# A change to a kernel

A Trainium2 kernel in raw Bass. Each change is traced through the code before it is run; then its result is given, and at the end why.

## The inputs

The reference program's inputs, by name, type and shape:

~~~text
x: float32 [2500, 256]
src: int32 [40000]
dst: int32 [40000]
edge_type_8: int32 [40000]
L0_gnn_W1: float32 [8, 256, 256]
L0_gnn_self_w1: float32 [256, 256]
L0_gnn_b1: float32 [256]
L0_gnn_W2: float32 [8, 256, 256]
L0_gnn_self_w2: float32 [256, 256]
L0_gnn_b2: float32 [256]
L0_ffn_gate_w: float32 [256, 8]
L0_ffn_gate_b: float32 [8]
L0_ffn_w1: float32 [8, 256, 1024]
L0_ffn_b1: float32 [8, 1024]
L0_ffn_w2: float32 [8, 1024, 256]
L0_ffn_b2: float32 [8, 256]
~~~

## The kernel

This version passes the check below. Parts that the changes do not touch are left out, as marked.

~~~python
from contextlib import ExitStack
import numpy as np
import concourse.bass as bass
from concourse import mybir
F32 = mybir.dt.float32
R32 = mybir.dt.float32r
I32 = mybir.dt.int32
U32 = mybir.dt.uint32
ALU = mybir.AluOpType
ACT = mybir.ActivationFunctionType
AX = mybir.AxisListType
N, D, R, E = 2500, 256, 8, 40000
P = 125
NK = N // P
H = D // 128
ROW = 2 * D + 2
TERMS = R + 1
CHUNKS = E // P
GROUP_CHUNKS = 16
GROUPS = CHUNKS // GROUP_CHUNKS
WIN = 16
KEYS = R * WIN
GROUP_WIN = 152
WINDOW_PASSES = -(-N // WIN)
NPAD = ((WINDOW_PASSES - 1) * WIN + GROUP_WIN + 127) // 128 * 128
EDGE_TILE, EDGE_TILES = 80, 4
RING = 16
HOTS = 8
OFFSETS = 8
SUMS = 4
STAGE = 8
STAGES = GROUP_CHUNKS // STAGE
SPAN = GROUP_WIN * R * H
POOL_ROWS = (3, 11, 19)
SUMMED_CREDIT = RING + 1
ADDED_CREDIT = SUMMED_CREDIT + 1
W_STEPS = R * H * H
SELF_BLOCKS = 5
SELF_COLS = N // SELF_BLOCKS
EPS = 1e-5
EXPERTS, FF = 8, 1024
FT = FF // 128
CAP = -(-5 * N // (4 * EXPERTS))
SLOT_TILE, SLOT_TILES = 98, 4
SLOTS = SLOT_TILE * SLOT_TILES
# ... lines 46 to 48 left out
GNN_AT = B2_AT + EXPERTS * H
BIASES = GNN_AT + 2 * H
NO_ROW = 8192
FLT_MAX = 3.4028234663852886e38
NAN_INF_TO = 10000.0
def w_steps_after(u):
    first, slots = 1, GROUP_CHUNKS - 3
    done = lambda v: min(W_STEPS, max(0, (v - first) * W_STEPS // slots))
    return range(done(u), done(u + 1))
def build(nc, io, out):
    with ExitStack() as ctx:
        def sb(name, shape, dt=F32):
            return ctx.enter_context(nc.sbuf_tensor(name, shape, dt))
        def sem(name):
            return ctx.enter_context(nc.semaphore(name))
        table = [nc.dram_tensor(f"table{l}", (N, D), F32, kind="Internal").ap() for l in range(2)]
        disp = nc.dram_tensor("dispatched", (EXPERTS * SLOTS, ROW), F32, kind="Internal").ap()
        rows = sb("rows", [P, NK, ROW])
        f_rows, x_rows = rows[:, :, 0:D], rows[:, :, D:2 * D]
# ... lines 68 to 79 left out
        stage = sb("stage", [P, STAGES, STAGE], U32)
        ident = sb("ident", [128, 128])
        tri = sb("tri", [P, P])
        ones = sb("ones", [1, 128])
        empty_rows = sb("empty_rows", [128, 2, ROW])
        zeros = empty_rows[:, 0, 0:2 * D]
        key_iota_i = sb("key_iota_i", [P, KEYS], I32)
# ... lines 87 to 89 left out
        bias_rows = sb("bias_rows", [BIASES, 128])
        bias_cols = sb("bias_cols", [128, BIASES])
        stats = sb("stats", [P, NK, 6])
        ln = sb("ln", [P, 8, NK])
        gate_w = sb("gate_w", [128, H, EXPERTS])
        gate_b = sb("gate_b", [P, EXPERTS])
        lg = sb("lg", [P, 4, NK, EXPERTS])
        picked = sb("picked", [P, EXPERTS, NK])
        counts = sb("counts", [P, EXPERTS, NK])
        tok = sb("tok", [P, 12, NK])
# ... lines 100 to 106 left out
        def in_turn(stack, name, shape, dt=F32):
            return stack.enter_context(nc.sbuf_tensor(name, shape, dt))
# ... lines 109 to 126 left out
        with nc.sbuf_tensor("mid_full", [128, FT, SLOTS], F32) as mid_full:
            pass
        mid_lo = sb("mid_lo", [128, FT, SLOTS], R32)
        def first_weights(w):
            return w[:, 0:2048].rearrange("p (h f) -> p h f", h=H)
        def second_weights(w):
            return w[:, 2048:4096].rearrange("p (t d) -> p t d", t=FT)
        bank = [ctx.enter_context(nc.psum_tensor(f"bank{i}", [128, 512], F32)) for i in range(8)]
        chunk_sum = [bank[4 + i][:, 0:H * KEYS].rearrange("p (h k) -> p h k", h=H) for i in range(SUMS)]
        edges_in, gate_in, bias_in = sem("edges_in"), sem("gate_in"), sem("bias_in")
# ... lines 137 to 144 left out
        var_ready, std_ready = sem("var_ready"), sem("std_ready")
        rows_ready = sem("rows_ready")
        rows_ready_p = sem("rows_ready_p")
        norm_ready = sem("norm_ready")
        turned, turned_used = sem("turned"), sem("turned_used")
        passes_ready = sem("passes_ready")
        disp_empty, disp_in, over_out = sem("disp_empty"), sem("disp_in"), sem("over_out")
        L = []
# ... lines 153 to 158 left out
                w_added=s("w_added"), self_done=s("self_done"), self_out=s("self_out"), cols_in=s("cols_in"),
                complete=s("complete"), relu=s("relu"), back=s("back"), back_a=s("back_a"), back_v=s("back_v"),
                claimed=s("claimed")))
        logits_done, scores_ready, exps_ready = sem("logits_done"), sem("scores_ready"), sem("exps_ready")
        totals_ready, before_ready = sem("totals_ready"), sem("before_ready")
        slots_ready = sem("slots_ready")
        pair = lambda name: [sem(f"{name}0"), sem(f"{name}1")]
# ... lines 166 to 172 left out
        def in_register(eng, value):
            return value if isinstance(value, int) else eng.snap(value)
        def passes_of(eng):
            eng.wait_ge(passes_ready, 1)
            return eng.value_load(passes_i[0:1, 0:1], min_val=1, max_val=WINDOW_PASSES)
        def strided_cols(buf, h, k0, nk):
            return buf[:, h, 0:N].rearrange("c (p k) -> c k p", k=NK)[:, k0:k0 + nk, :]
        def rows_normalised(eng, before, k):
            by_pool = sum(row < k for row in POOL_ROWS)
            eng.wait_ge(rows_ready, before * (NK - len(POOL_ROWS)) + k - by_pool)
            if by_pool:
                eng.wait_ge(rows_ready_p, before * len(POOL_ROWS) + by_pool)
        block = ctx.enter_context(nc.Block())
        @block.sync
        def _(sp):
            x_v = io["x"].rearrange("(p k) d -> p k d", k=NK)
            for i in range(4):
                sp.dma_start(x_rows[:, 5 * i:5 * i + 5, :], x_v[:, 5 * i:5 * i + 5, :]).then_inc(x_in[i], 16)
            sp.dma_start(bias_rows[0:B2_AT, :], io["L0_ffn_b1"].rearrange("e (t c) -> (e t) c", c=128))\
              .then_inc(bias_in, 16)
# ... lines 193 to 198 left out
            def load_weights(l, h):
                sp.dma_start(weights[l][:, h, 0:R, :],
                             io[f"L0_gnn_W{l + 1}"][:, h * 128:h * 128 + 128, :].rearrange("r c o -> c r o"))\
                  .then_inc(weights_in[l], 16)
                sp.dma_start(weights[l][:, h, R, :], io[f"L0_gnn_self_w{l + 1}"][h * 128:h * 128 + 128, :])\
                  .then_inc(weights_in[l], 16)
# ... lines 205 to 207 left out
            for i in range(5):
                rows_normalised(sp, 0, 4 * i + 4)
                sp.dma_start(t_v[:, 4 * i:4 * i + 4, :], f_rows[:, 4 * i:4 * i + 4, :]).then_inc(L[0]["table_in"], 16)
            sp.wait_ge(consts, 1)
            for i in range(EXPERTS):
# ... lines 213 to 215 left out
                for j in range(0, SLOT_TILES, 2):
                    sp.wait_ge(L[0]["w_done"], 2 * H + (2 * i + 1 + j // 2) * H)
                    sp.dma_start(disp[i * SLOTS:(i + 1) * SLOTS, :].rearrange("(p j) d -> p j d", j=SLOT_TILES)
                                 [:, j:j + 2, :], empty_rows[0:SLOT_TILE, :, :])\
                      .then_inc(disp_empty, 16)
            sp.dma_start(gate_w[:, :, :], io["L0_ffn_gate_w"].rearrange("(h c) e -> c h e", c=128)).then_inc(gate_in, 16)
            sp.dma_start(gate_b[:, :], io["L0_ffn_gate_b"].rearrange("(a e) -> a e", a=1).to_broadcast([P, EXPERTS]))\
              .then_inc(gate_in, 16)
            t_v = table[1].rearrange("(p k) d -> p k d", k=NK)
            for i in range(5):
                sp.wait_ge(L[0]["back_a"], i + 1)
                sp.wait_ge(L[0]["back_v"], i + 1)
                sp.dma_start(t_v[:, 4 * i:4 * i + 4, :], f_rows[:, 4 * i:4 * i + 4, :]).then_inc(L[1]["table_in"], 16)
            def load_w1(e):
                sp.dma_start(w_raw[:, 0:2048], io["L0_ffn_w1"][bass.ds(e, 1), :, :]
                             .rearrange("a (h c) f -> c (a h) f", c=128)).then_inc(w1_in, 16)
            def load_w2(e):
                sp.dma_start(w_raw[:, 2048:4096], io["L0_ffn_w2"][bass.ds(e, 1), :, :]
                             .rearrange("a (t c) d -> c (a t) d", c=128)).then_inc(w2_in, 16)
            def slot_part(e, first, last):
                return disp[bass.ds(e * SLOTS, SLOTS), first:last].rearrange("(p j) d -> p j d", j=SLOT_TILES)
            def load_ahead(e, v, more=True):
                if more:
                    sp.wait_ge(w1_split, e)
# ... lines 240 to 264 left out
        def _(pool):
# ... lines 266 to 282 left out
            def normalise(nth):
                pool.wait_ge(norm_ready, nth)
                for k in POOL_ROWS:
                    pool.tensor_scalar(f_rows[:, k, :], x_rows[:, k, :], ln[:, 0, k:k + 1], ln[:, 4, k:k + 1],
                                       ALU.subtract, ALU.mult).then_inc(rows_ready_p, 1)
            normalise(1)
            for l in range(2):
                S = L[l]
# ... lines 291 to 304 left out
                            ).then_inc(S["slot"][q], 16)
            normalise(2)
            pool.wait_ge(disp_empty, 2 * EXPERTS * 16)
            pool.wait_ge(slots_ready, 1)
            for k in range(NK):
                pool.indirect_dma_start(
                    disp, bass.IndirectOffsetOnAxis(ap=slot_to[:, k:k + 1], axis=0), rows[:, k, :], None,
                    bounds_check=EXPERTS * SLOTS - 1, oob_is_err=False).then_inc(disp_in, 16)
            for k in range(NK):
                pool.indirect_dma_start(
                    out, bass.IndirectOffsetOnAxis(ap=token_over[:, k:k + 1], axis=0), x_rows[:, k, :], None,
                    bounds_check=N - 1, oob_is_err=False).then_inc(over_out, 16)
            def send(half, v, part=None):
                e = half * 2 + v
                pool.wait_ge(y_result, e + 1 + (part or 0))
                pool.sem_inc(L[1]["claimed"], 1)
                for j in range(SLOT_TILES) if part is None else range(2 * part, 2 * part + 2):
                    pool.indirect_dma_start(
                        out, bass.IndirectOffsetOnAxis(ap=slot_info[v][:, j, 0:1], axis=0), y_out[v][:, j, :], None,
                        bounds_check=N - 1, oob_is_err=False).then_inc(y_sent[v], 16)
            with pool.Fori(0, EXPERTS // 2 - 1) as half:
                for v in range(2):
# ... lines 327 to 334 left out
        def _(act):
# ... lines 336 to 339 left out
            for j in range(3):
                nc.scalar.activation(edges_f[:, j], edges_i[:, j], ACT.Copy).then_inc(edges_as_f, 1)
            act.wait_ge(edges_turned, 3)
            nc.scalar.activation(edges_t[:, 0, 0:CHUNKS], bank[4][:P, 0:CHUNKS], ACT.Copy).then_inc(edges_copied, 1)
            nc.scalar.activation(edges_t[:, 1, 0:CHUNKS], bank[5][:P, 0:CHUNKS], ACT.Copy, scale=float(WIN), bias=1.0)\
                .then_inc(edges_copied, 1)
            nc.scalar.activation(edges_t[:, 2, CHUNKS:], bank[6][:P, 0:GROUP_CHUNKS], ACT.Copy)
            nc.scalar.activation(edges_t[:, 2, 0:CHUNKS], bank[6][:P, 0:CHUNKS], ACT.Copy).then_inc(edges_copied, 1)
            act.drain()
            def stage_indices(l, c, s):
                nc.scalar.activation(stage[:, s, :], edges_t[:, 2, bass.ds(c, STAGE)], ACT.Copy)\
                    .then_inc(L[l]["staged"], 1)
            def clear_accum(l, odd):
                nc.scalar.activation(
                    accum[:, bass.ds(odd * SPAN, SPAN)].rearrange("c (a b) -> c a b", b=GROUP_WIN),
                    zeros[:, None, 0:GROUP_WIN].to_broadcast([128, R * H, GROUP_WIN]), ACT.Copy)\
                    .then_inc(L[l]["zeroed"], 1)
# ... lines 357 to 361 left out
            nc.scalar.activation(bias_cols[:, :], bank[3][:, 0:BIASES], ACT.Copy)\
                .then_inc(bias_copied, 1)
            act.wait_ge(var_ready, 1)
            nc.scalar.activation(ln[:, 3, :], ln[:, 2, :], ACT.Sqrt).then_inc(std_ready, 1)
            def turned_out(first, count, per, dest):
                for i in range(count):
                    act.wait_ge(turned, first + i + 1)
                    nc.scalar.activation(dest(i), bank[4 + (first + i) % 4][:, 0:4 * per]
                                         .rearrange("c (k p) -> c k p", k=4), ACT.Copy).then_inc(turned_used, 1)
            def dest_cols(buf):
                return lambda i: strided_cols(buf, i % H, 4 * (i // H), 4)
            turned_out(0, 5 * H, P, dest_cols(cols[0]))
            for l in range(2):
                S = L[l]
                def stage_ahead(k, g, s):
                    act.wait_ge(S["slot"][(s + 1) * STAGE - 1], k * (GROUPS * 16) + g * 16 + 16)
                    stage_indices(l, g * GROUP_CHUNKS + (GROUP_CHUNKS + s * STAGE), s)
                def ahead(k, g):
                    for s in range(STAGES):
                        stage_ahead(k, g, s)
                    act.wait_ge(S["w_done"], k * (GROUPS * H) + g * H + 2 * H)
                    clear_accum(l, (g + 1) % 2)
                stage_ahead(0, 0, 0)
                act.wait_ge(bias_copied, 1)
                at = GNN_AT + H * l
                for i in range(SELF_BLOCKS * H):
# ... lines 388 to 403 left out
                if l == 0:
# ... lines 405 to 412 left out
                    act.wait_ge(S["back"], NK // 2)
                    nc.scalar.activation(cols[1][:, 1, 0:N], cols[1][:, 1, 0:N], ACT.Relu).then_inc(S["relu"], 1)
            def split_w1(e):
                act.wait_ge(w1_in, e * 16 + 16)
                nc.scalar.activation(w_hi[:, 0:2048], w_raw[:, 0:2048], ACT.Copy).then_inc(w1_hi, 1)
            act.wait_ge(L[1]["complete"], 1)
            split_w1(0)
            act.wait_ge(var_ready, 2)
            nc.scalar.activation(ln[:, 3, :], ln[:, 2, :], ACT.Sqrt).then_inc(std_ready, 1)
            turned_out(5 * H, 5 * H, P, dest_cols(cols[1]))
            act.wait_ge(scores_ready, 1)
            nc.scalar.activation(lg[:, 1], lg[:, 0], ACT.Exp).then_inc(exps_ready, 1)
            def slots_high(e):
                for h in range(H):
                    act.wait_ge(slots_turned, e * H + (h + 1))
                    nc.scalar.activation(slot_hi[:, h, :], bank[4 + h][:, 0:SLOTS], ACT.Copy).then_inc(slots_hi, 1)
            def expert(half, v, first=False, last=False):
                e = half * 2 + v
                for t in range(FT):
                    act.wait_ge(mid_done, e * FT + (t + 1))
                    nc.scalar.activation(mid_full[:, t, :], bank[t % 2][:, 0:SLOTS], ACT.Relu,
                                         bias=bias_cols[:, bass.ds(e * FT + t, 1)]).then_inc(mid_out, 1)
                    if t % 2:
                        if t == 1:
                            act.wait_ge(w2_in, e * 16 + 16)
                        at = 2048 + t // 2 * 512
                        nc.scalar.activation(w_hi[:, at:at + 512], w_raw[:, at:at + 512], ACT.Copy).then_inc(w2_hi, 1)
                if not last:
                    split_w1(e + 1)
                if not first:
                    scale(half - (1 - v), 1 - v)
                if not last:
                    slots_high(e + 1)
                for h in range(H):
                    act.wait_ge(y_done, e * H + (h + 1))
                    nc.scalar.activation(y_cols[:, h, :], bank[6 + h][:, 0:SLOTS], ACT.Identity,
                                         bias=bias_cols[:, bass.ds(B2_AT + e * H + h, 1)]).then_inc(y_cols_in, 1)
            def scale(half, v):
                e = half * 2 + v
                act.wait_ge(info_in[v], half * 16 + 16)
                for j in range(SLOT_TILES):
                    act.wait_ge(y_turned, e * 2 + (j // 2 + 1))
                    nc.scalar.activation(y_raw[v][:, j, :], bank[2 + j // 2][:SLOT_TILE, j % 2 * D:(j % 2 + 1) * D],
                                         ACT.Copy, scale=slot_info[v][:, j, 1:2].bitcast(F32)).then_inc(y_scaled, 1)
            slots_high(0)
            expert(0, 0, first=True)
# ... lines 459 to 466 left out
        def _(pe):
# ... lines 468 to 480 left out
            pe.wait_ge(bias_in, 4 * 16)
            nc.tensor.transpose(bank[3][:, 0:BIASES], bias_rows[:, :], ident[0:BIASES, 0:BIASES])\
                .then_inc(bias_turned, 1)
            def turn_rows(first, rows, ready):
                for i in range(5 * H):
                    k0, h, n = 4 * (i // H), i % H, first + i
                    rows_normalised(pe, ready, k0 + 4)
                    if i >= 4:
                        pe.wait_ge(turned_used, n - 3)
                    for j in range(4):
                        last = nc.tensor.transpose(bank[4 + n % 4][:, j * P:(j + 1) * P],
                                                   rows[:, k0 + j, h * 128:(h + 1) * 128], ident[0:P, 0:P])
                    last.then_inc(turned, 1)
            pe.wait_ge(edges_copied, 3)
            turn_rows(0, f_rows, 0)
            for l in range(2):
                S = L[l]
                pe.sem_inc(S["summed"], SUMMED_CREDIT)
                pe.sem_inc(S["w_done"], 2 * H)
                feats = cols[l]
                if l == 0:
                    pe.wait_ge(turned_used, 5 * H)
                else:
                    pe.wait_ge(L[0]["back_a"], 5)
                    pe.wait_ge(L[0]["back_v"], 5)
                def self_step(i):
                    b, ho = i // H, i % H
                    if i >= 2:
                        pe.wait_ge(S["self_out"], i - 1)
                    for h in range(H):
                        last = nc.tensor.matmul(bank[2 + i % 2][:, 0:SELF_COLS],
                                                weights[l][:, h, R, ho * 128:(ho + 1) * 128],
                                                feats[:, h, b * SELF_COLS:(b + 1) * SELF_COLS],
                                                start=(h == 0), stop=(h == H - 1))
                    last.then_inc(S["self_done"], 1)
                def weight_step(k, g, w):
                    ho, r, h = w // (R * H), w % (R * H) // H, w % H
                    if w == 0:
                        pe.wait_ge(S["added"], k * CHUNKS + g * GROUP_CHUNKS + ADDED_CREDIT)
                    if r == h == 0:
                        pe.wait_ge(S["w_added"], k * (GROUPS * H) + (g - 1) * H + (ho + 1))
                    at = ((g - 1) % 2) * SPAN + (h * R + r) * GROUP_WIN
                    ins = nc.tensor.matmul(bank[2 + ho][:, 0:GROUP_WIN], weights[l][:, h, r, ho * 128:(ho + 1) * 128],
                                           accum[:, bass.ds(at, GROUP_WIN)],
                                           start=(r == h == 0), stop=(w % (R * H) == R * H - 1))
                    if w % (R * H) == R * H - 1:
                        ins.then_inc(S["w_done"], 1)
                def group(k, g, between=lambda u: None):
                    chunks = in_register(pe, k * CHUNKS + g * GROUP_CHUNKS)
                    hots = in_register(pe, k * (CHUNKS + HOTS) + g * GROUP_CHUNKS)
                    gathers = in_register(pe, k * (GROUPS * 16) + g * 16)
                    for u in range(GROUP_CHUNKS):
                        q = u % RING
                        pe.wait_ge(S["slot"][q], gathers + 16)
                        pe.wait_ge(S["hot"], hots + (u + 1))
                        pe.wait_ge(S["added"], chunks + (u + ADDED_CREDIT - SUMS + 1))
                        for h in range(H):
                            last = nc.tensor.matmul(chunk_sum[u % SUMS][:, h, :], ring[:, q, h * 128:(h + 1) * 128],
                                                    hot[:, u % HOTS, :], start=True, stop=True)
                        last.then_inc(S["summed"], 1)
                        between(u)
                def self_steps(u):
                    if u == STAGE:
                        pe.wait_ge(weights_in[l], 2 * H * 16)
                        if l == 1:
                            pe.wait_ge(L[0]["relu"], 2)
                    for i in range(u - STAGE, u - STAGE + 1 if u < GROUP_CHUNKS - 1 else SELF_BLOCKS * H):
                        if i >= 0:
                            self_step(i)
                def one_pass(k, between=lambda u: None):
                    pe.wait_ge(S["starts"], k + 1)
                    nc.tensor.matmul(bank[0][:P, 0:CHUNKS], ones[0:1, 0:P], start_row[0:1, :], start=True, stop=True)\
                        .then_inc(S["starts_wide"], 1)
                    group(k, 0, between)
                    if isinstance(k, int):
                        pe.wait_ge(S["self_out"], SELF_BLOCKS * H)
                    with pe.Fori(1, GROUPS) as g:
                        def weight_steps(u):
                            for w in w_steps_after(u):
                                weight_step(k, g, w)
# ... lines 561 to 570 left out
                for i in range(NK // 2):
                    if i >= 4:
                        if l == 0 and i % 2 == 0:
                            pe.wait_ge(S["back_a"], (i - 4) // 2 + 1)
                        elif l == 0:
                            pe.wait_ge(S["back_v"], (i - 4) // 2 + 1)
                        else:
                            pe.wait_ge(S["back_v"], i - 3)
                    for j in range(4):
                        k0, h = 2 * i + j // H, j % H
                        last = nc.tensor.transpose(bank[4 + i % 4][:P, j * 128:(j + 1) * 128],
                                                   strided_cols(res, h, k0, 1)[:, 0, :], ident[:, :])
                    last.then_inc(S["back"], 1)
            pe.wait_ge(L[1]["back_v"], NK // 2)
            turn_rows(5 * H, f_rows, 1)
            pe.wait_ge(turned_used, 2 * 5 * H)
            pe.wait_ge(gate_in, 2 * 16)
            for k in range(NK):
                for h in range(H):
                    last = nc.tensor.matmul(bank[2][:P, k * EXPERTS:(k + 1) * EXPERTS],
                                            strided_cols(cols[1], h, k, 1)[:, 0, :], gate_w[:, h, :],
                                            start=(h == 0), stop=(h == H - 1))
            last.then_inc(logits_done, 1)
            pe.wait_ge(totals_ready, 1)
            nc.tensor.matmul(bank[3][:P, 0:EXPERTS], tri[:, :], counts[:, :, NK - 1], start=True, stop=True)\
                .then_inc(before_ready, 1)
            def products(to, hi, lo, x_hi, x_lo, first, last):
                nc.tensor.matmul(to, hi, x_hi, start=first, stop=False)
                nc.tensor.matmul(to, hi, x_lo, start=False, stop=False)
                return nc.tensor.matmul(to, lo, x_hi, start=False, stop=last)
            def turn_slots(half, v):
                pe.wait_ge(slot_rows_in[v], half * 16 + 16)
                for h in range(H):
                    for j in range(SLOT_TILES):
                        last = nc.tensor.transpose(bank[4 + h][:, j * SLOT_TILE:(j + 1) * SLOT_TILE],
                                                   slot_rows[v][:, j, h * 128:(h + 1) * 128],
                                                   ident[0:SLOT_TILE, 0:SLOT_TILE])
                    last.then_inc(slots_turned, 1)
            def turn_back(half, v):
                e = half * 2 + v
                pe.wait_ge(y_cols_in, e * H + H)
                if not (isinstance(e, int) and e == 0):
                    pe.wait_ge(y_scaled, e * SLOT_TILES)
                for j in range(SLOT_TILES):
                    for h in range(H):
                        at = j % 2 * D + h * 128
                        last = nc.tensor.transpose(bank[2 + j // 2][:SLOT_TILE, at:at + 128],
                                                   y_cols[:, h, j * SLOT_TILE:(j + 1) * SLOT_TILE], ident[:, :])
                    if j % 2:
                        last.then_inc(y_turned, 1)
            def expert(half, v, first=False, last_one=False):
                e = half * 2 + v
                pe.wait_ge(slots_split, e * H + H)
                pe.wait_ge(w1_split, e + 1)
                for t in range(FT):
                    if not first or t >= 2:
                        pe.wait_ge(mid_out, e * FT + (t - 1))
                    at = slice(t * 128, (t + 1) * 128)
                    for h in range(H):
                        last = products(bank[t % 2][:, 0:SLOTS],
                                        first_weights(w_hi)[:, h, at], first_weights(w_lo)[:, h, at],
                                        slot_hi[:, h, :], slot_lo[:, h, :], h == 0, h == H - 1)
                    last.then_inc(mid_done, 1)
                if not first:
                    turn_back(half - (1 - v), 1 - v)
                if not last_one:
                    turn_slots(half + v, 1 - v)
                for ho in range(H):
                    if not first:
                        pe.wait_ge(y_cols_in, e * H)
                    at = slice(ho * 128, (ho + 1) * 128)
                    for t in range(FT):
                        if ho == 0 and t % 2 == 0:
                            pe.wait_ge(mid_split, e * (FT // 2) + (t // 2 + 1))
                            pe.wait_ge(w2_split, e * (FT // 2) + (t // 2 + 1))
                        last = products(bank[6 + ho][:, 0:SLOTS],
                                        second_weights(w_hi)[:, t, at], second_weights(w_lo)[:, t, at],
                                        mid_hi[:, t, :], mid_lo[:, t, :], t == 0, t == FT - 1)
                    last.then_inc(y_done, 1)
# ... lines 650 to 659 left out
        def _(dve):
            V = nc.vector
# ... lines 662 to 666 left out
            V.tensor_reduce(spans[:, 0, :], edges_f[:, 0], AX.X, ALU.min)
            V.tensor_reduce(spans[:, 1, :], edges_f[:, 0], AX.X, ALU.max).then_inc(spans_done, 1)
            def layer_norm(nth, arrived):
                for k in range(NK):
                    arrived(k)
                    V.bn_stats(stats[:, k, :], x_rows[:, k, :])
                dve.drain()
                V.tensor_tensor(ln[:, 0, :], stats[:, :, 1], stats[:, :, 4], ALU.add)
                V.tensor_tensor(ln[:, 1, :], stats[:, :, 1], stats[:, :, 4], ALU.subtract)
                V.tensor_tensor(ln[:, 2, :], stats[:, :, 2], stats[:, :, 5], ALU.add)
                dve.drain()
                V.tensor_scalar(ln[:, 0, :], ln[:, 0, :], 0.5, None, ALU.mult)
                V.scalar_tensor_tensor(ln[:, 5, :], ln[:, 1, :], 0.25, ln[:, 1, :], ALU.mult, ALU.mult)
                V.tensor_scalar(ln[:, 2, :], ln[:, 2, :], 1.0 / D, EPS, ALU.mult, ALU.add)
                dve.drain()
                V.tensor_tensor(ln[:, 2, :], ln[:, 2, :], ln[:, 5, :], ALU.add).then_inc(var_ready, 1)
                dve.wait_ge(std_ready, nth)
                V.reciprocal(ln[:, 4, :], ln[:, 3, :])
                dve.drain()
                V.tensor_tensor(ln[:, 4, :], ln[:, 4, :], ln[:, 2, :], ALU.mult)
                dve.drain()
                V.tensor_tensor(ln[:, 4, :], ln[:, 4, :], ln[:, 3, :], ALU.add)
                dve.drain()
                V.tensor_scalar(ln[:, 4, :], ln[:, 4, :], 0.5, None, ALU.mult)
                dve.drain()
                V.reciprocal(ln[:, 4, :], ln[:, 4, :])
                dve.drain().then_inc(norm_ready, 1)
                for k in range(NK):
                    if k not in POOL_ROWS:
                        V.tensor_scalar(f_rows[:, k, :], x_rows[:, k, :], ln[:, 0, k:k + 1], ln[:, 4, k:k + 1],
                                        ALU.subtract, ALU.mult).then_inc(rows_ready, 1)
            layer_norm(1, lambda k: dve.wait_ge(x_in[k // 5], 16))
            dve.wait_ge(spans_turned, 1)
            V.tensor_copy(low, bank[0][0:1, 0:CHUNKS])
            def by_group(v):
                return v.rearrange("a (g c) -> a g c", c=GROUP_CHUNKS)
            def of_first(v):
                return by_group(v)[:, :, 0:1].to_broadcast([1, GROUPS, GROUP_CHUNKS])
# ... lines 705 to 723 left out
            V.tensor_scalar(passes_i[:, :], one_pass, float(1 - WINDOW_PASSES), float(WINDOW_PASSES),
                            ALU.mult, ALU.add).then_inc(passes_ready, 1)
            step, moved = flag[:, 5:6], flag[:, 6:7]
            for l in range(2):
                S = L[l]
# ... lines 729 to 732 left out
                def windows(k):
                    dve.drain()
                    V.tensor_scalar(start_row[:, :], first_start, moved, None, ALU.add).then_inc(S["starts"], 1)
                    dve.drain()
                    V.tensor_tensor(moved, moved, step, ALU.add)
# ... lines 738 to 756 left out
                def one_hot(c, u):
                    V.tensor_scalar(hot[:, u % HOTS, :], key_iota[:, :], key[:, bass.ds(c, 1)],
                                    None, ALU.is_equal).then_inc(S["hot"], 1)
                def add_chunk(chunks, buf, off, u):
                    at = accum[:, bass.ds(buf, SPAN)].rearrange("c (h r n) -> c h r n", h=H, r=R)\
                        [:, :, :, bass.ds(off, WIN)]
                    dve.wait_ge(S["summed"], chunks + (u + SUMMED_CREDIT + 1))
                    dve.wait_ge(S["added"], chunks + (u + ADDED_CREDIT))
                    V.tensor_tensor(at, chunk_sum[u % SUMS].rearrange("c h (r n) -> c h r n", r=R), at, ALU.add)\
                        .then_inc(S["added"], 1)
                def add_weighted(k, g, ho):
                    base = dve.value_load(base_i[0:1, bass.ds(g - 1, 1)], min_val=0, max_val=NPAD - GROUP_WIN)
                    at = res[:, ho, bass.ds(base, GROUP_WIN)]
                    dve.wait_ge(S["w_done"], k * (GROUPS * H) + g * H + (ho + 3))
                    dve.wait_ge(S["w_added"], k * (GROUPS * H) + g * H + ho)
                    V.tensor_tensor(at, bank[2 + ho][:, 0:GROUP_WIN], at, ALU.add).then_inc(S["w_added"], 1)
                def group(k, g, first=False):
                    chunks = in_register(dve, k * CHUNKS + g * GROUP_CHUNKS)
                    column = in_register(dve, g * GROUP_CHUNKS)
                    buf = in_register(dve, (g % 2) * SPAN)
                    for u in range(GROUP_CHUNKS):
                        if u % OFFSETS == 0:
                            dve.load(off_regs, off_i[0:1, bass.ds(column + u, OFFSETS)])
                            offs = [dve.snap(r, min_val=0, max_val=GROUP_WIN - WIN) for r in off_regs]
                        if u == 0:
                            dve.wait_ge(S["zeroed"], k * GROUPS + g + 1)
                        add_chunk(chunks, buf, offs[u % OFFSETS], u)
                        one_hot(column + (u + HOTS), u)
                        if l == 1 and isinstance(k, int) and first and u == SUMS:
                            V.tensor_scalar(cols[1][:, 0, 0:N], cols[1][:, 0, 0:N], 0.0, None, ALU.max)\
                                .then_inc(L[0]["relu"], 1)
                        if not first and u in (GROUP_CHUNKS // 2 + 1, GROUP_CHUNKS - 1):
                            add_weighted(k, g, int(u == GROUP_CHUNKS - 1))
# ... lines 790 to 808 left out
                if l == 0:
                    for i in range(1, NK // 2, 2):
                        dve.wait_ge(S["back"], i + 1)
                        V.tensor_scalar(f_rows[:, 2 * i:2 * i + 2, :],
                                        bank[4 + i % 4][:P, :].rearrange("p (k d) -> p k d", k=2), 0.0, None, ALU.max)\
                            .then_inc(S["back_v"], 1)
                else:
                    for i in range(NK // 2):
                        dve.wait_ge(S["back"], i + 1)
                        V.tensor_tensor(x_rows[:, 2 * i:2 * i + 2, :], x_rows[:, 2 * i:2 * i + 2, :],
                                        bank[4 + i % 4][:P, :].rearrange("p (k d) -> p k d", k=2), ALU.add)\
                            .then_inc(S["back_v"], 1)
            layer_norm(2, lambda k: dve.wait_ge(L[1]["back_v"], k // 2 + 1))
            def split_w1(e):
                dve.wait_ge(w1_hi, e + 1)
                V.tensor_tensor(w_lo[:, 0:2048], w_raw[:, 0:2048], w_hi[:, 0:2048].bitcast(F32), ALU.subtract)\
                    .then_inc(w1_split, 1)
            split_w1(0)
            wide = [P, NK, EXPERTS]
            dve.wait_ge(logits_done, 1)
            dve.wait_ge(gate_in, 2 * 16)
            V.tensor_tensor(lg[:, 0], bank[2][:P, 0:NK * EXPERTS].rearrange("p (k e) -> p k e", k=NK),
                            gate_b[:, None, :].to_broadcast(wide), ALU.add)
            dve.drain()
            V.tensor_reduce(tok[:, 0, :], lg[:, 0], AX.X, ALU.max)
            dve.drain()
            V.tensor_tensor(lg[:, 0], lg[:, 0], tok[:, 0, :, None].to_broadcast(wide), ALU.subtract)\
                .then_inc(scores_ready, 1)
            dve.wait_ge(exps_ready, 1)
            V.tensor_reduce(tok[:, 1, :], lg[:, 1], AX.X, ALU.add)
            dve.drain()
            V.reciprocal(tok[:, 2, :], tok[:, 1, :])
# ... lines 841 to 860 left out
            for e in range(EXPERTS):
                last = V.tensor_tensor_scan(counts[:, e, :], picked[:, e, :], zeros[:P, 0:NK], 0.0, ALU.add, ALU.add)
            last.then_inc(totals_ready, 1)
            dve.wait_ge(before_ready, 1)
            place = lg[:, 1].rearrange("p k e -> p (k e)").rearrange("p (e k) -> p e k", e=EXPERTS)
            V.tensor_tensor(place, counts[:, :, :],
                            bank[3][:P, 0:EXPERTS, None].to_broadcast([P, EXPERTS, NK]), ALU.add)
# ... lines 868 to 889 left out
            def result(half, v, tiles=slice(0, SLOT_TILES)):
                e = half * 2 + v
                dve.wait_ge(y_scaled, e * SLOT_TILES + tiles.stop)
                V.tensor_scalar(y_finite[:, tiles, :], y_raw[v][:, tiles, :], 0.0, 0.0, ALU.mult, ALU.is_equal)
                V.tensor_scalar(y_over[:, tiles, :], y_raw[v][:, tiles, :], FLT_MAX, NAN_INF_TO, ALU.is_gt, ALU.mult)
                V.tensor_scalar(y_under[:, tiles, :], y_raw[v][:, tiles, :], -FLT_MAX, -NAN_INF_TO, ALU.is_lt, ALU.mult)
                dve.drain()
                if not (isinstance(half, int) and half == 0):
                    dve.wait_ge(y_sent[v], half * (SLOT_TILES * 16))
                V.tensor_tensor(y_out[v][:, tiles, :], y_over[:, tiles, :], y_under[:, tiles, :], ALU.add)
                dve.drain()
                V.copy_predicated(y_out[v][:, tiles, :], y_finite[:, tiles, :], y_raw[v][:, tiles, :])
                dve.drain()
                dve.wait_ge(slot_res_in[v], half * 16 + 16)
                V.tensor_tensor(y_out[v][:, tiles, :], y_out[v][:, tiles, :], slot_res[v][:, tiles, :], ALU.add).then_inc(y_result, 1)
            def split_slots(e):
                for h in range(H):
                    dve.wait_ge(slots_hi, e * H + (h + 1))
                    V.tensor_tensor(slot_lo[:, h, :], bank[4 + h][:, 0:SLOTS], slot_hi[:, h, :].bitcast(F32),
                                    ALU.subtract).then_inc(slots_split, 1)
            def expert(half, v, first=False, last=False):
                e = half * 2 + v
                for q in range(FT // 2):
                    two = slice(2 * q, 2 * q + 2)
                    dve.wait_ge(mid_out, e * FT + (2 * q + 2))
                    V.tensor_copy(mid_hi[:, two, :], mid_full[:, two, :])
                    dve.drain()
                    V.tensor_tensor(mid_lo[:, two, :], mid_full[:, two, :], mid_hi[:, two, :].bitcast(F32),
                                    ALU.subtract).then_inc(mid_split, 1)
                    at = 2048 + q * 512
                    dve.wait_ge(w2_hi, e * 4 + (q + 1))
                    V.tensor_tensor(w_lo[:, at:at + 512], w_raw[:, at:at + 512], w_hi[:, at:at + 512].bitcast(F32),
                                    ALU.subtract).then_inc(w2_split, 1)
                if not last:
                    split_w1(e + 1)
                    split_slots(e + 1)
                if not first:
                    result(half - (1 - v), 1 - v)
            split_slots(0)
            expert(0, 0, first=True)
            expert(0, 1)
            with dve.Fori(1, EXPERTS // 2 - 1) as half:
# ... lines 932 to 937 left out
INPUTS = ["x", "src", "dst", "edge_type_8", "L0_gnn_W1", "L0_gnn_self_w1", "L0_gnn_b1", "L0_gnn_W2",
          "L0_gnn_self_w2", "L0_gnn_b2", "L0_ffn_gate_w", "L0_ffn_gate_b", "L0_ffn_w1", "L0_ffn_b1",
          "L0_ffn_w2", "L0_ffn_b2"]
SHAPES = {"x": (N, D), "src": (E,), "dst": (E,), "edge_type_8": (E,),
# ... lines 942 to 945 left out
def declare(nc):
    io = {n: nc.dram_tensor(f"in_{n}", SHAPES[n], I32 if n in ("src", "dst", "edge_type_8") else F32,
                            kind="ExternalInput").ap() for n in INPUTS}
    build(nc, io, nc.dram_tensor("out", (N, D), F32, kind="ExternalOutput").ap())
def kernel(**inputs):
    import concourse.bacc as bacc
    from concourse.bass_utils import run_bass_kernel_spmd
    nc = bacc.Bacc("TRN2", target_bir_lowering=False, num_devices=1)
    declare(nc)
    arrays = {f"in_{n}": np.ascontiguousarray(inputs[n]) for n in INPUTS}
    return run_bass_kernel_spmd(nc, [arrays], core_ids=[0]).results[0]["out"]
~~~

## The check

Each version is built for the chip and then run in the instruction-level simulator with its race detector on. The run must end, and the outputs must be finite and agree with the reference within bounds. A version can fail by a data race, a semaphore race, a deadlock, NaN or inf, wrong values, a read of memory that it has not written, or a refusal by the build. The simulator fills memory that was never written with NaN and refuses most reads of bytes that still belong to an earlier tile.

## Change 1, to the kernel above

~~~diff
--- before.py
+++ after.py
@@ -80,7 +80,7 @@
         stage = sb("stage", [P, STAGES, STAGE], U32)
         ident = sb("ident", [128, 128])
         tri = sb("tri", [P, P])
-        ones = sb("ones", [1, 128])
+        ones = sb("ones", [128, 128])
         empty_rows = sb("empty_rows", [128, 2, ROW])
         zeros = empty_rows[:, 0, 0:2 * D]
         key_iota_i = sb("key_iota_i", [P, KEYS], I32)
@@ -90,9 +90,12 @@
         bias_rows = sb("bias_rows", [BIASES, 128])
         bias_cols = sb("bias_cols", [128, BIASES])
         stats = sb("stats", [P, NK, 6])
-        ln = sb("ln", [P, 8, NK])
+        norms = sb("norms", [P, 2, 7, NK])
+        mean, inv_std = ([norms[:, n, i, :] for n in range(2)] for i in (0, 6))
         gate_w = sb("gate_w", [128, H, EXPERTS])
         gate_b = sb("gate_b", [P, EXPERTS])
+        norm_gate = sb("norm_gate", [P, NK + 1, EXPERTS])
+        gate_parts = sb("gate_parts", [P, 2, NK, EXPERTS])
         lg = sb("lg", [P, 4, NK, EXPERTS])
         picked = sb("picked", [P, EXPERTS, NK])
         counts = sb("counts", [P, EXPERTS, NK])
@@ -159,7 +162,8 @@
                 w_added=s("w_added"), self_done=s("self_done"), self_out=s("self_out"), cols_in=s("cols_in"),
                 complete=s("complete"), relu=s("relu"), back=s("back"), back_a=s("back_a"), back_v=s("back_v"),
                 claimed=s("claimed")))
-        logits_done, scores_ready, exps_ready = sem("logits_done"), sem("scores_ready"), sem("exps_ready")
+        gate_products, norm_gate_out = sem("gate_products"), sem("norm_gate_out")
+        scores_ready, exps_ready = sem("scores_ready"), sem("exps_ready")
         totals_ready, before_ready = sem("totals_ready"), sem("before_ready")
         slots_ready = sem("slots_ready")
         pair = lambda name: [sem(f"{name}0"), sem(f"{name}1")]
@@ -180,7 +184,7 @@
         def rows_normalised(eng, before, k):
             by_pool = sum(row < k for row in POOL_ROWS)
             eng.wait_ge(rows_ready, before * (NK - len(POOL_ROWS)) + k - by_pool)
-            if by_pool:
+            if by_pool + before:
                 eng.wait_ge(rows_ready_p, before * len(POOL_ROWS) + by_pool)
         block = ctx.enter_context(nc.Block())
         @block.sync
@@ -283,7 +287,8 @@
             def normalise(nth):
                 pool.wait_ge(norm_ready, nth)
                 for k in POOL_ROWS:
-                    pool.tensor_scalar(f_rows[:, k, :], x_rows[:, k, :], ln[:, 0, k:k + 1], ln[:, 4, k:k + 1],
+                    pool.tensor_scalar(f_rows[:, k, :], x_rows[:, k, :], mean[nth - 1][:, k:k + 1],
+                                       inv_std[nth - 1][:, k:k + 1],
                                        ALU.subtract, ALU.mult).then_inc(rows_ready_p, 1)
             normalise(1)
             for l in range(2):
@@ -305,6 +310,7 @@
                             ).then_inc(S["slot"][q], 16)
             normalise(2)
             pool.wait_ge(disp_empty, 2 * EXPERTS * 16)
+            rows_normalised(pool, 1, NK)
             pool.wait_ge(slots_ready, 1)
             for k in range(NK):
                 pool.indirect_dma_start(
@@ -362,7 +368,7 @@
             nc.scalar.activation(bias_cols[:, :], bank[3][:, 0:BIASES], ACT.Copy)\
                 .then_inc(bias_copied, 1)
             act.wait_ge(var_ready, 1)
-            nc.scalar.activation(ln[:, 3, :], ln[:, 2, :], ACT.Sqrt).then_inc(std_ready, 1)
+            nc.scalar.activation(norms[:, 0, 3, :], norms[:, 0, 2, :], ACT.Sqrt).then_inc(std_ready, 1)
             def turned_out(first, count, per, dest):
                 for i in range(count):
                     act.wait_ge(turned, first + i + 1)
@@ -381,6 +387,10 @@
                         stage_ahead(k, g, s)
                     act.wait_ge(S["w_done"], k * (GROUPS * H) + g * H + 2 * H)
                     clear_accum(l, (g + 1) % 2)
+                if l == 1:
+                    act.wait_ge(gate_products, 1)
+                    nc.scalar.activation(norm_gate[:, :, :], bank[2][:P, 0:(NK + 1) * EXPERTS]
+                                         .rearrange("p (k e) -> p k e", e=EXPERTS), ACT.Copy).then_inc(norm_gate_out, 1)
                 stage_ahead(0, 0, 0)
                 act.wait_ge(bias_copied, 1)
                 at = GNN_AT + H * l
@@ -418,8 +428,7 @@
             act.wait_ge(L[1]["complete"], 1)
             split_w1(0)
             act.wait_ge(var_ready, 2)
-            nc.scalar.activation(ln[:, 3, :], ln[:, 2, :], ACT.Sqrt).then_inc(std_ready, 1)
-            turned_out(5 * H, 5 * H, P, dest_cols(cols[1]))
+            nc.scalar.activation(norms[:, 1, 3, :], norms[:, 1, 2, :], ACT.Sqrt).then_inc(std_ready, 1)
             act.wait_ge(scores_ready, 1)
             nc.scalar.activation(lg[:, 1], lg[:, 0], ACT.Exp).then_inc(exps_ready, 1)
             def slots_high(e):
@@ -481,18 +490,26 @@
             pe.wait_ge(bias_in, 4 * 16)
             nc.tensor.transpose(bank[3][:, 0:BIASES], bias_rows[:, :], ident[0:BIASES, 0:BIASES])\
                 .then_inc(bias_turned, 1)
-            def turn_rows(first, rows, ready):
+            def turn_rows():
                 for i in range(5 * H):
-                    k0, h, n = 4 * (i // H), i % H, first + i
-                    rows_normalised(pe, ready, k0 + 4)
+                    k0, h = 4 * (i // H), i % H
+                    rows_normalised(pe, 0, k0 + 4)
                     if i >= 4:
-                        pe.wait_ge(turned_used, n - 3)
+                        pe.wait_ge(turned_used, i - 3)
                     for j in range(4):
-                        last = nc.tensor.transpose(bank[4 + n % 4][:, j * P:(j + 1) * P],
-                                                   rows[:, k0 + j, h * 128:(h + 1) * 128], ident[0:P, 0:P])
+                        last = nc.tensor.transpose(bank[4 + i % 4][:, j * P:(j + 1) * P],
+                                                   f_rows[:, k0 + j, h * 128:(h + 1) * 128], ident[0:P, 0:P])
                     last.then_inc(turned, 1)
+            def gate_product(columns, weight_sums=False):
+                pe.wait_ge(gate_in, 2 * 16)
+                for k in range(NK + int(weight_sums)):
+                    for h in range(H):
+                        what = strided_cols(columns, h, k, 1)[:, 0, :] if k < NK else ones[:, 0:P]
+                        last = nc.tensor.matmul(bank[2][:P, k * EXPERTS:(k + 1) * EXPERTS], what, gate_w[:, h, :],
+                                                start=(h == 0), stop=(h == H - 1))
+                last.then_inc(gate_products, 1)
             pe.wait_ge(edges_copied, 3)
-            turn_rows(0, f_rows, 0)
+            turn_rows()
             for l in range(2):
                 S = L[l]
                 pe.sem_inc(S["summed"], SUMMED_CREDIT)
@@ -544,6 +561,7 @@
                         pe.wait_ge(weights_in[l], 2 * H * 16)
                         if l == 1:
                             pe.wait_ge(L[0]["relu"], 2)
+                            pe.wait_ge(norm_gate_out, 1)
                     for i in range(u - STAGE, u - STAGE + 1 if u < GROUP_CHUNKS - 1 else SELF_BLOCKS * H):
                         if i >= 0:
                             self_step(i)
@@ -551,6 +569,8 @@
                     pe.wait_ge(S["starts"], k + 1)
                     nc.tensor.matmul(bank[0][:P, 0:CHUNKS], ones[0:1, 0:P], start_row[0:1, :], start=True, stop=True)\
                         .then_inc(S["starts_wide"], 1)
+                    if l == 1 and isinstance(k, int):
+                        gate_product(cols[0], weight_sums=True)
                     group(k, 0, between)
                     if isinstance(k, int):
                         pe.wait_ge(S["self_out"], SELF_BLOCKS * H)
@@ -581,16 +601,7 @@
                         last = nc.tensor.transpose(bank[4 + i % 4][:P, j * 128:(j + 1) * 128],
                                                    strided_cols(res, h, k0, 1)[:, 0, :], ident[:, :])
                     last.then_inc(S["back"], 1)
-            pe.wait_ge(L[1]["back_v"], NK // 2)
-            turn_rows(5 * H, f_rows, 1)
-            pe.wait_ge(turned_used, 2 * 5 * H)
-            pe.wait_ge(gate_in, 2 * 16)
-            for k in range(NK):
-                for h in range(H):
-                    last = nc.tensor.matmul(bank[2][:P, k * EXPERTS:(k + 1) * EXPERTS],
-                                            strided_cols(cols[1], h, k, 1)[:, 0, :], gate_w[:, h, :],
-                                            start=(h == 0), stop=(h == H - 1))
-            last.then_inc(logits_done, 1)
+            gate_product(cols[0])
             pe.wait_ge(totals_ready, 1)
             nc.tensor.matmul(bank[3][:P, 0:EXPERTS], tri[:, :], counts[:, :, NK - 1], start=True, stop=True)\
                 .then_inc(before_ready, 1)
@@ -667,6 +678,7 @@
             V.tensor_reduce(spans[:, 0, :], edges_f[:, 0], AX.X, ALU.min)
             V.tensor_reduce(spans[:, 1, :], edges_f[:, 0], AX.X, ALU.max).then_inc(spans_done, 1)
             def layer_norm(nth, arrived):
+                ln = norms[:, nth - 1]
                 for k in range(NK):
                     arrived(k)
                     V.bn_stats(stats[:, k, :], x_rows[:, k, :])
@@ -689,13 +701,15 @@
                 dve.drain()
                 V.tensor_scalar(ln[:, 4, :], ln[:, 4, :], 0.5, None, ALU.mult)
                 dve.drain()
-                V.reciprocal(ln[:, 4, :], ln[:, 4, :])
+                V.reciprocal(ln[:, 6, :], ln[:, 4, :])
                 dve.drain().then_inc(norm_ready, 1)
-                for k in range(NK):
+            def normalise(nth, first, last):
+                for k in range(first, last):
                     if k not in POOL_ROWS:
-                        V.tensor_scalar(f_rows[:, k, :], x_rows[:, k, :], ln[:, 0, k:k + 1], ln[:, 4, k:k + 1],
-                                        ALU.subtract, ALU.mult).then_inc(rows_ready, 1)
+                        V.tensor_scalar(f_rows[:, k, :], x_rows[:, k, :], mean[nth - 1][:, k:k + 1],
+                                        inv_std[nth - 1][:, k:k + 1], ALU.subtract, ALU.mult).then_inc(rows_ready, 1)
             layer_norm(1, lambda k: dve.wait_ge(x_in[k // 5], 16))
+            normalise(1, 0, NK)
             dve.wait_ge(spans_turned, 1)
             V.tensor_copy(low, bank[0][0:1, 0:CHUNKS])
             def by_group(v):
@@ -823,17 +837,31 @@
                 dve.wait_ge(w1_hi, e + 1)
                 V.tensor_tensor(w_lo[:, 0:2048], w_raw[:, 0:2048], w_hi[:, 0:2048].bitcast(F32), ALU.subtract)\
                     .then_inc(w1_split, 1)
-            split_w1(0)
             wide = [P, NK, EXPERTS]
-            dve.wait_ge(logits_done, 1)
+            parts = [gate_parts[:, i] for i in range(2)]
+            dve.wait_ge(norm_gate_out, 1)
+            V.tensor_tensor(parts[0], norm_gate[:, 0:NK, :], norms[:, 0, 4, :, None].to_broadcast(wide), ALU.mult)
+            V.tensor_tensor(tok[:, 8, :], mean[0], mean[1], ALU.subtract)
+            dve.drain()
+            V.tensor_tensor(parts[1], norm_gate[:, NK:NK + 1, :].to_broadcast(wide),
+                            tok[:, 8, :, None].to_broadcast(wide), ALU.mult)
+            dve.drain()
+            V.tensor_tensor(parts[0], parts[0], parts[1], ALU.add)
+            normalise(2, 0, 14)
             dve.wait_ge(gate_in, 2 * 16)
-            V.tensor_tensor(lg[:, 0], bank[2][:P, 0:NK * EXPERTS].rearrange("p (k e) -> p k e", k=NK),
-                            gate_b[:, None, :].to_broadcast(wide), ALU.add)
+            dve.wait_ge(gate_products, 2)
+            V.tensor_tensor(lg[:, 0], bank[2][:P, 0:NK * EXPERTS].rearrange("p (k e) -> p k e", k=NK), parts[0],
+                            ALU.add)
+            dve.drain()
+            V.tensor_tensor(lg[:, 0], lg[:, 0], inv_std[1][:, :, None].to_broadcast(wide), ALU.mult)
+            dve.drain()
+            V.tensor_tensor(lg[:, 0], lg[:, 0], gate_b[:, None, :].to_broadcast(wide), ALU.add)
             dve.drain()
             V.tensor_reduce(tok[:, 0, :], lg[:, 0], AX.X, ALU.max)
             dve.drain()
             V.tensor_tensor(lg[:, 0], lg[:, 0], tok[:, 0, :, None].to_broadcast(wide), ALU.subtract)\
                 .then_inc(scores_ready, 1)
+            normalise(2, 14, 17)
             dve.wait_ge(exps_ready, 1)
             V.tensor_reduce(tok[:, 1, :], lg[:, 1], AX.X, ALU.add)
             dve.drain()
@@ -861,6 +889,7 @@
             for e in range(EXPERTS):
                 last = V.tensor_tensor_scan(counts[:, e, :], picked[:, e, :], zeros[:P, 0:NK], 0.0, ALU.add, ALU.add)
             last.then_inc(totals_ready, 1)
+            normalise(2, 17, NK)
             dve.wait_ge(before_ready, 1)
             place = lg[:, 1].rearrange("p k e -> p (k e)").rearrange("p (e k) -> p e k", e=EXPERTS)
             V.tensor_tensor(place, counts[:, :, :],
@@ -925,6 +954,7 @@
                     split_slots(e + 1)
                 if not first:
                     result(half - (1 - v), 1 - v)
+            split_w1(0)
             split_slots(0)
             expert(0, 0, first=True)
             expert(0, 1)
~~~

### Trace

**Step 1. Inventory.**
- `ones` grows from [1,128] to [128,128].
- `ln` [P,8,NK] becomes `norms` [P,2,7,NK], with views `mean` (row 0) and `inv_std` (row 6). `norm_gate` [P,21,8] and `gate_parts` [P,2,20,8] are new.
- `logits_done` goes; `gate_products` and `norm_gate_out` come.
- `rows_normalised` waits on `rows_ready_p` also when `before` is 1.
- Pool: `normalise` takes the new views; `rows_normalised(pool, 1, NK)` precedes the scatter.
- ACT: Sqrt operands are renamed; `bank[2]` columns 0:168 are copied to `norm_gate` at layer 1; the second `turned_out` goes.
- PE: `turn_rows` serves the first norm only. `gate_product` writes `bank[2]` from `cols[0]` twice. `self_steps` waits on `norm_gate_out`. The old logit block and its waits go.
- DVE: `layer_norm` loses its row loop, and std stays in row 4. `normalise(2, ...)` is split 0:14, 14:17, 17:20. The gate arithmetic is new. `split_w1(0)` moves down.

**Step 2. Arithmetic.** Let G be the gate weights. The first product is norm1·G. Multiplied by row 4 of norm 1 (std, since the reciprocal now lands in row 6) it gives x·G − mean1·sum(G). Adding (mean1 − mean2)·sum(G), then res·G, then multiplying by `inv_std[1]` and adding `gate_b`, gives the gate logits of the second norm. Product 20 uses `ones[:, 0:P]` with K=128, M=125, so every output partition holds sum(G). The algebra is right.

**Step 3. `ones`.** Are partitions 1 to 127 written? The memset is among the left-out lines and is not altered. A whole-tensor memset would cover them; the printed lines do not settle it.

**Step 4. First gate product.** It reads `cols[0]`, filled by `turned_out`; at l=0 PE waited `turned_used` ≥ 10. At l=1 the result buffer is `cols[0]`, because `cols[1]` is the layer-0 result that gets the Relu. Can ACT overwrite it early? ACT waits `gate_products` ≥ 1 before its self outputs. `bank[2]` is rewritten by `self_step(0)` only at u=8, after `pe.wait_ge(norm_gate_out, 1)`. The columns end at 21·8 = 168, inside 512. `gate_in` reaches 32 from SP during layer 0. Both sides are held.

**Step 5. Is there a cycle?** ACT stops at `gate_products` ≥ 1 before `stage_ahead(0, 0, 0)`. PE sends that before `group(0, 0)`; after the layer-0 waits on `back_a` and `back_v`, `one_pass` needs only `starts` ≥ 1 from DVE and `gate_in` for it. The printed part of `windows` waits for nothing from ACT's layer 1. No printed edge returns to ACT; part of `one_pass` and `windows` is left out.

**Step 6. Second gate product.** PE issues it after the last layer-1 transposes of `res`, which read the same finished `cols[0]`. The last DVE read of `bank[2]` is the `add_weighted` that completes that result; the completion wait sits in left-out lines. `gate_products` reaches 2, which DVE awaits. The start flags work on disjoint column slices one at a time, so clearing bits harms no open group.

**Step 7. Waits lost with `turn_rows`.** `pe.wait_ge(L[1]["back_v"], NK // 2)` and the `turned_used` wait are gone. The next writes to banks 4 and 5 are in `turn_slots`, after `totals_ready` ≥ 1. DVE signals that after its `back_v` additions, whose values `layer_norm` awaited. `turn_back` reuses `bank[2]` after the same signal, by when DVE has read the logits. These orders survive.

**Step 8. Scatter.** The pool wait is `rows_ready` ≥ 17 + 20 − 3 = 34 and `rows_ready_p` ≥ 3 + 3 = 6. DVE supplies 17 + 17, with the three calls covering 0..13, 14..16, 17..19 without rows 3, 11, 19. Pool supplies 6. The count closes.

**Step 9. `split_w1(0)` moved.** It needs `w1_hi` ≥ 1, from ACT after `complete`. Printed DVE waits before it are `norm_gate_out`, `gate_in`, `gate_products`, `exps_ready` and `before_ready`; none needs `w1_split`. Lines 868 to 889 and part of `load_ahead` are left out.

**Step 10. DVE dependencies in the new block.** `parts[0]` and `tok[:, 8, :]` are written, then `dve.drain()`. `parts[1]` is written, then `dve.drain()`. Next comes `V.tensor_tensor(parts[0], parts[0], parts[1], ALU.add)`, with neither an increment nor a drain. `normalise(2, 0, 14)` follows: twelve `tensor_scalar` instructions (k=0, 1, 2, 4 up to 13, without 3 and 11), each incrementing `rows_ready`, which DVE never waits on. Then come `gate_in` ≥ 32 and `gate_products` ≥ 2, and the next instruction reads `parts[0]`.

Does either wait carry the add's completion? `gate_in` is from SP's DMAs in layer 0. The second `gate_products` increment is from PE, whose last DVE input is `L[1]["back_v"]`, raised before `layer_norm(2)`. Neither is downstream of the add. The first drain inside the new chain after it comes behind the reading instruction.

**Step 11. Do twelve intervening instructions close it?** The Trainium skill's VectorE page says the per-op pipeline flush does not make a same-engine read-after-write safe. It also reports that, on silicon, one intervening op removed the stale read. So the chip would probably read good data, but the check also requires recorded ordering. The kernel's own habits matter here: `layer_norm(2, lambda k: dve.wait_ge(L[1]["back_v"], k // 2 + 1))` makes DVE wait on its own increments, although nine other additions separate the x_rows write at k=0 from its read. `add_chunk` likewise waits on DVE's own `added` across an intervening `one_hot`. Distance is evidently not taken as order, and the `parts[0]` pair has nothing but distance.

**Step 12. Remaining DVE pairs.** The three `lg[:, 0]` stages have drains between them. The subtraction reaches the Exp by `scores_ready` and returns by `exps_ready`. `counts` passes through `totals_ready` and `before_ready` around `normalise(2, 17, NK)`. `mean[1]` and `inv_std[1]` are behind the drain carrying `norm_ready`. Only `parts[0]` stands open.

**Step 13. Weighing.** The missing order between the `parts[0]` add and its read exists on every schedule, and a race detector should report it when the logits are formed. The unseen fill of `ones` is a smaller risk; it would surface earlier, as a never-written read. Values and semaphore counts otherwise agree. The forecast is a data race on `gate_parts` within DVE.

Verdict before the run: it fails with a data race (chance of passing: 19 in 100).

### Result

The version failed with a data race.

~~~text
RaceCondition: Single-core race (core 0)
READ(gate_parts) without proper synchronization with prior op WRITE(gate_parts) which is DVE instruction #1520, but this READ is only synchronized with DVE instructions through #1519.
Prior Instruction I-7377 : DVE TensorTensor out=[dt.float32@gate_parts_set:[[320, 125], [1, 160]]] in=[dt.float32@gate_parts_set:[[320, 125], [1, 160]], dt.float32@gate_parts_set+160:[[320, 125], [1, 160]]] op=AluOpType.add 
Current Instruction I-7392 : DVE TensorTensor wait:S[gate_products]>=2 out=[dt.float32@lg_set:[[640, 125], [1, 160]]] in=[dt.float32@bank2_set:[[512, 125], [1, 160]], dt.float32@gate_parts_set:[[320, 125], [1, 160]]] op=AluOpType.add 
~~~

## Trying a fix

Step 10 found this fault: #1520 is the `parts[0]` add, and I-7392 the logits read behind `gate_products` >= 2, synchronised only through #1519. A DVE drain between them is needed; directly after the add, it matches the drains of its two predecessors. No other printed pair lacks a drain or a wait that orders it.

~~~diff
--- before.py
+++ after.py
@@ -848,4 +848,5 @@
             dve.drain()
             V.tensor_tensor(parts[0], parts[0], parts[1], ALU.add)
+            dve.drain()
             normalise(2, 0, 14)
             dve.wait_ge(gate_in, 2 * 16)
~~~

The drain completes the add before `normalise(2, 0, 14)` starts, so the later read of `parts[0]` is ordered. It changes no semaphore count, no space and no value, and waits for no other engine, so it adds no deadlock. The remaining risk is a second fault further on, in the moved `split_w1(0)`, the scatter, or a buffer shared through left-out lines; the printed waits there appear to hold. Chance of passing: 86 in 100.

The patched version passed the check.

The run confirms that the missing order on `parts[0]` was the fault and that no second one lay behind it under this check; the patched version was not run on a chip. The drain cures the fault and keeps the whole of the change. An increment on the add, awaited before the logits, would be another cure, so a drain was not the only one.

## Why change 1 failed

The message sets the rule: a same-engine read has to be synchronised with the write's completion, and distance is not order. Before change 1 the pair did not exist: the logits took `bank[2]` and `gate_b`.

On a chip the fault is likely harmless: the VectorE page found one intervening op enough to remove stale reads. That run was not of this pair, and this kernel was not run on a chip.

The trace in hindsight. The forecast was right, and by the true cause. Step 10 decided it by asking whether either wait lies downstream of the add, and step 11 rightly refused to take distance as order.

Step 3 left open the fill of `ones`, and steps 4, 5, 6, 7 and 9 leaned partly on left-out lines. The patched version keeps that code unchanged, and it passed the check.

To carry over. When a DVE instruction reads what an earlier DVE instruction wrote, check that a drain, or a wait downstream of that write, stands between the two, whether or not other work lies there; intervening instructions and waits on semaphores that were not downstream of the write did not satisfy the race check here.
